# A change to a kernel

A Trainium2 kernel in raw Bass. Each change is traced through the code before it is run; then its result is given, and at the end why.

## The inputs

The reference program's inputs, by name, type and shape:

~~~text
x: float32 [6250, 128]
src: int32 [200000]
dst: int32 [200000]
L0_gnn_kernel: float32 [256, 128]
L0_gnn_bias: float32 [128]
L1_gnn_Wq: float32 [128, 128]
L1_gnn_bq: float32 [128]
L1_gnn_Wk: float32 [128, 128]
L1_gnn_bk: float32 [128]
L1_gnn_Wv: float32 [128, 128]
L1_gnn_bv: float32 [128]
L1_gnn_gamma: float32 [128]
L1_gnn_beta: float32 [128]
~~~

## The kernel

This version passes the check below. Parts that the changes do not touch are left out, as marked.

~~~python
from contextlib import ExitStack
import numpy as np
import concourse.bass as bass
from concourse import mybir
P = 128
FP32 = mybir.dt.float32
BF16 = mybir.dt.bfloat16
I32 = mybir.dt.int32
ALU = mybir.AluOpType
ACT = mybir.ActivationFunctionType
AX = mybir.AxisListType
N_NODES = 6250
N_EDGES = 200000
D = 128
HEADS = 8
HEAD_DIM = D // HEADS
W = D + HEADS
COLS = -(-N_EDGES // P)
SLOTS = COLS * P
FULL_TILES = N_EDGES // P
TAIL_EDGES = N_EDGES - FULL_TILES * P
NODE_TILES = -(-N_NODES // P)
NODE_SLOTS = NODE_TILES * P
LAST_NODES = N_NODES - (NODE_TILES - 1) * P
PAD_SRC = NODE_SLOTS - 1
LO = 64
LO_BITS = LO.bit_length() - 1
HI = NODE_SLOTS // LO
OFF_TABLE = 1 << 20
G = 4
GROUPS = -(-COLS // G)
GA = 12
STEPS_A = -(-COLS // GA)
ROW_GROUPS = 4
ROW_EDGES = ROW_GROUPS * G * P
SCATTER_SEMS = 4
J = 16
BLOCKS = -(-COLS // J)
RING0 = 4
RING1 = 3
NT = 4
NODE_STEPS = -(-NODE_TILES // NT)
CT = 512 // W
CROSS_STEPS = -(-NODE_TILES // CT)
class Count:
    def __init__(self, sem):
        self.sem, self.n = sem, 0
    def inc(self, ins, by=1):
        ins.then_inc(self.sem, by)
        self.n += by
        return self.n
def build(nc, x, src, dst, k0, b0, wq, bq, wk, bk, wv, bv, gamma, beta, out):
    def sb(name, shape, dt):
        return nc.sbuf_tensor(name, shape, dt).__enter__()
    def sbp(phase, name, shape, dt):
        return phase.enter_context(nc.sbuf_tensor(name, shape, dt))
    def sem(name):
        return nc.semaphore(name).__enter__()
    dram = lambda name, shape, dt: nc.dram_tensor(name, shape, dt, kind="Internal").ap()
# ... lines 60 to 66 left out
    bank = [nc.psum_tensor(f"bank{i}", [P, 512], FP32).__enter__() for i in range(8)]
    ident = sb("ident", [P, P], FP32)
# ... lines 69 to 71 left out
    earlier = sb("earlier", [P, G * P], BF16)
    before = sb("before", [HI, HI], FP32)
    ones = sb("ones", [P, P], FP32)
# ... lines 75 to 77 left out
    xs = sb("xs", [P, NODE_TILES, D], FP32)
    hs = sb("hs", [P, NODE_TILES, D], FP32)
    bnd = sb("bnd", [P, 2, NODE_TILES], FP32)
    deg = sb("deg", [P, NODE_TILES], FP32)
    has = sb("has", [P, NODE_TILES], FP32)
    rcnt = sb("rcnt", [P, NODE_TILES], FP32)
    tmpn = sb("tmpn", [P, NODE_TILES], FP32)
    end_i = sb("end_i", [P, NODE_TILES], I32)
    start_i = sb("start_i", [P, NODE_TILES], I32)
    lastn = sb("lastn", [P, NODE_TILES], FP32)
# ... lines 88 to 98 left out
    k0_s = sb("k0_s", [P, 2, D], FP32)
    wn = sb("wn", [P, 3, D], FP32)
    wT = sb("wT", [P, 3, D], FP32)
    brow = sb("brow", [1, 4, D], FP32)
    gam = sb("gam", [P, D], FP32)
    bet = sb("bet", [P, D], FP32)
    s_ld = sem("s_ld")
    s_clr = sem("s_clr")
    s_wl = sem("s_wl")
    s_wt = sem("s_wt")
    s_wTr = sem("s_wTr")
    def after(v, c, n=None):
        v.wait_ge(c.sem, c.n if n is None else n)
    with nc.Block() as block:
        c_pool = Count(sem("s_const"))
        @block.sync
        def _(sp):
            for i, w in enumerate((wq, wk, wv)):
                sp.dma_start(wn[:, i, :], w).then_inc(s_wl, 16)
            sp.dma_start(k0_s[:, :, :], k0.rearrange("(t p) f -> p t f", p=P)).then_inc(s_wl, 16)
            for i, b in enumerate((b0, bq, bk, bv)):
                sp.dma_start(brow[0:1, i, :], b.rearrange("(a n) -> a n", a=1)).then_inc(s_wl, 16)
            for t, b in ((gam, gamma), (bet, beta)):
                sp.dma_start(t[:, :], b.rearrange("(a n) -> a n", a=1).to_broadcast([P, D]))\
                  .then_inc(s_wl, 16)
            sp.wait_ge(s_wl, 16 * 10)
        @block.gpsimd
        def _(g):
            c_pool.inc(g.memset(ident[:, :], 0.0))
            c_pool.inc(g.memset(ones[:, :], 1.0))
            c_pool.inc(g.memset(earlier[:, :], 1.0))
            c_pool.inc(g.memset(before[:, :], 1.0))
            c_pool.inc(g.memset(nxt_i[:, :], -1))
            c_pool.inc(g.iota(iota_free[:, :], pattern=[[1, P]], base=0, channel_multiplier=0,
                              allow_small_or_imprecise_dtypes=True))
            c_pool.inc(g.iota(iota_hi[:, :, :], pattern=[[1, HI], [0, GA]], base=0, channel_multiplier=0,
                              allow_small_or_imprecise_dtypes=True))
            c_pool.inc(g.iota(tile_base[:, :], pattern=[[P, NODE_TILES]], base=0, channel_multiplier=0,
                              allow_small_or_imprecise_dtypes=True))
            after(g, c_pool)
            c_pool.inc(g.affine_select(out=ident[:, :], in_=ident[:, :], compare_op=ALU.not_equal,
                                       fill=1.0, base=0, pattern=[[-1, P]], channel_multiplier=1))
            e = earlier[:, (G - 1) * P:G * P]
            c_pool.inc(g.affine_select(out=e, in_=e, compare_op=ALU.is_gt, fill=0.0, base=0,
                                       pattern=[[-1, P]], channel_multiplier=1))
            c_pool.inc(g.affine_select(out=before[:, :], in_=before[:, :], compare_op=ALU.is_gt,
                                       fill=0.0, base=0, pattern=[[1, HI]], channel_multiplier=-1))
            after(g, c_pool)
            c_pool.inc(g.tensor_copy(identb[:, :], ident[:, :]))
            after(g, c_pool)
# ... lines 149 to 156 left out
    with ExitStack() as phase:
        pairs = sbp(phase, "pairs", [P, COLS, 2], I32)
        nat = sbp(phase, "nat", [P, 2, -(-COLS // P), P], I32)
        natf = sbp(phase, "natf", [P, 2, -(-COLS // P), P], FP32)
        src_f = sbp(phase, "src_f", [P, COLS], FP32)
        part_i = sbp(phase, "part_i", [P, COLS], I32)
        hi_b = sbp(phase, "hi_b", [P, COLS], BF16)
        lo_b = sbp(phase, "lo_b", [P, COLS], BF16)
        within = sbp(phase, "within", [P, COLS], FP32)
# ... lines 166 to 179 left out
        RC = -(-COLS // P)
        tail_rows = FULL_TILES - (RC - 1) * P
        s_nat = sem("s_nat")
        s_clear = sem("s_clear")
        s_natf = sem("s_natf")
        s_tr = sem("s_tr")
        s_trfree = sem("s_trfree")
        s_oha = sem("s_oha")
        s_ha = sem("s_ha")
        s_tot = sem("s_tot")
        s_ro = sem("s_ro")
# ... lines 191 to 211 left out
        with nc.Block() as block:
# ... lines 213 to 249 left out
            def _(v):
                c = Count(sem("s_v1"))
                v.memset(nat[:, 0, :, :], PAD_SRC).then_inc(s_clear, 1)
                v.memset(nat[:, 1, :, :], 0).then_inc(s_clear, 1)
                v.memset(xs[:, NODE_TILES - 1, :], 0.0).then_inc(s_clr, 1)
                v.wait_ge(s_nat, 16 * 6)
                v.wait_ge(s_clear, 2)
                for i in range(2):
                    v.tensor_copy(natf[:, i, :, :], nat[:, i, :, :]).then_inc(s_natf, 1)
                for k in range(2 * RC):
                    i, r = k % 2, k // 2
                    m = min(P, COLS - r * P)
                    v.wait_ge(s_tr, k + 1)
                    t = bank[k % 4][:, 0:m]
                    if i == 0:
                        c.inc(v.tensor_copy(src_f[:, r * P:r * P + m], t))
                    v.tensor_copy(pairs[:, r * P:r * P + m, i], t).then_inc(s_trfree, 1)
                v.wait_ge(s_trfree, 2 * RC)
                c.inc(v.tensor_scalar(out=part_i[:, :], in0=pairs[:, :, 0], scalar1=LO_BITS, scalar2=None,
                                      op0=ALU.arith_shift_right))
                after(v, c)
                c.inc(v.tensor_copy(hi_b[:, :], part_i[:, :]))
                after(v, c)
                c.inc(v.tensor_scalar(out=part_i[:, :], in0=pairs[:, :, 0], scalar1=LO - 1, scalar2=None,
                                      op0=ALU.bitwise_and))
                after(v, c)
                c.inc(v.tensor_copy(lo_b[:, :], part_i[:, :]))
                after(v, c)
                def one_hot(out, numbers, t0, m):
                    n = out.shape[1]
                    return v.tensor_tensor(out=out[:, :, 0:m], in0=iota_hi[:, 0:n, 0:m],
                                           in1=numbers[:, t0:t0 + m].unsqueeze(1).to_broadcast([P, n, m]),
                                           op=ALU.is_equal)
# ... lines 283 to 388 left out
            def _(t):
                for i in range(3):
                    ins = t.transpose(bank[7][:, i * P:(i + 1) * P], wn[:, i, :], ident[:, :])
                ins.then_inc(s_wt, 1)
                for k in range(2 * RC):
                    i, r = k % 2, k // 2
                    m = min(P, COLS - r * P)
                    t.wait_ge(s_natf, 2)
                    if k >= 4:
                        t.wait_ge(s_trfree, k - 3)
                    t.transpose(bank[k % 4][:, 0:m], natf[0:m, i, r, :], ident[0:m, 0:m]).then_inc(s_tr, 1)
                for k in range(STEPS_A):
                    m = min(GA, COLS - k * GA)
                    t.wait_ge(s_oha, 2 * k + 2)
                    for i in range(m):
                        ins = t.matmul(bank[6][0:HI, 0:LO], oh_hi_a[:, k % 2, :, i], oh_lo_a[:, k % 2, :, i],
                                       start=(k == 0 and i == 0), stop=(k * GA + i == COLS - 1))
                    ins.then_inc(s_ha, 1)
                t.wait_ge(s_wTr, 1)
                t.wait_ge(s_tot, 1)
                t.matmul(bank[7][0:HI, 0:1], before[:, :], scan[:, LO - 1:LO], start=True, stop=True)\
                 .then_inc(s_ro, 1)
                def count(g):
                    m = tiles_of(g)
                    t.wait_ge(s_oh, 2 * g + 2)
                    if g >= 2:
                        t.wait_ge(s_ht, g - 1)
                        t.wait_ge(s_tb, g - 1)
                    bb = bank[g % 2][:, :].bitcast(BF16)
                    for i in range(m):
                        ins = t.transpose(bb[0:HI, i * P:(i + 1) * P], oh_hi[:, g % 2, :, i], identb[:, :])
                    ins.then_inc(s_pt, 1)
                    for i in range(m):
                        ins = t.matmul(bank[2 + g % 2][0:HI, 0:LO], oh_hi[:, g % 2, :, i],
                                       oh_lo[:, g % 2, :, i], start=(i == 0), stop=(i == m - 1))
                    ins.then_inc(s_hg, 1)
                count(0)
                for g in range(GROUPS):
                    if g + 1 < GROUPS:
                        count(g + 1)
                    t.wait_ge(s_ht, g + 1)
                    t.wait_ge(s_tb, g)
                    if g >= 2:
                        t.wait_ge(s_pick, g - 1)
                    for i in range(tiles_of(g)):
                        ins = t.matmul(bank[4 + g % 2][:, i * LO:(i + 1) * LO],
                                       oh_hiT[:, g % 2, i * P:(i + 1) * P], table[:, g % 2, :],
                                       start=True, stop=True)
                    ins.then_inc(s_lk, 1)
            @block.scalar
            def _(a):
                a.wait_ge(s_wt, 1)
                a.activation(wT[:, :, :], bank[7][:, 0:3 * P].rearrange("p (a b) -> p a b", b=P), ACT.Copy)\
                 .then_inc(s_wTr, 1)
                for g in range(GROUPS):
                    n = tiles_of(g) * P
                    a.wait_ge(s_pt, g + 1)
                    if g >= 2:
                        a.wait_ge(s_lk, g - 1)
                    a.activation(oh_hiT[:, g % 2, 0:n], bank[g % 2][:, :].bitcast(BF16)[0:HI, 0:n],
                                 ACT.Copy).then_inc(s_ht, 1)
                    if g == 2 * NODE_TILES + 1:
                        a.wait_ge(s_var0, 1)
                        a.activation(rstd[:, :], rstd[:, :], ACT.Sqrt).then_inc(s_root0, 1)
            @block.gpsimd
            def _(g):
                for t in range(COLS):
                    if t % G == 0:
                        g.wait_ge(s_pos, t // G + 1)
                    g.indirect_dma_start(out=sorted_d, out_offset=bass.IndirectOffsetOnAxis(place[:, t:t + 1], 0),
                                         in_=pairs[:, t, :], in_offset=None)\
                     .then_inc(s_sc[t % SCATTER_SEMS], 16)
                for i in range(SCATTER_SEMS):
                    g.wait_ge(s_sc[i], 16 * len(range(i, COLS, SCATTER_SEMS)))
    mine = sb("mine", [P, NODE_TILES, P], FP32)
    s_so = sem("s_so")
    with nc.Block() as block:
        @block.sync
        def _(sp):
            view = sorted_d.rearrange("(p c) k -> p c k", c=COLS)
            with nc.allow_non_contiguous_dma("one element per partition, and bounds by node"):
                sp.dma_start(sed[:, :, :], view).then_inc(s_so, 16)
                sp.dma_start(nxt_i[0:P - 1, :], view[1:P, 0, 0:1]).then_inc(s_so, 16)
                for i in range(2):
                    sp.dma_start(bnd[:, i, :], bounds_d[i, :].rearrange("(n p) -> p n", p=P))\
                      .then_inc(s_so, 16)
        @block.vector
        def _(v):
            c = Count(sem("s_v2"))
            v.wait_ge(s_so, 64)
            c.inc(v.memset(same[:, 0:1], 0.0))
            c.inc(v.tensor_tensor(out=same[:, 1:], in0=sed[:, 1:, 0], in1=sed[:, 0:COLS - 1, 0],
                                  op=ALU.is_equal))
            c.inc(v.tensor_copy(last[:, :], sed[:, COLS - 1, 0:1]))
            c.inc(v.tensor_copy(nxt[:, :], nxt_i[:, :]))
            c.inc(v.tensor_tensor(out=deg[:, :], in0=bnd[:, 1, :], in1=bnd[:, 0, :], op=ALU.subtract))
            after(v, c)
            c.inc(v.tensor_copy(same_i[:, :], same[:, :]))
            c.inc(v.tensor_tensor(out=goes_on[:, :], in0=last[:, :], in1=nxt[:, :], op=ALU.is_equal))
            c.inc(v.tensor_scalar(out=lastn[:, :], in0=tile_base[:, :], scalar1=last[:, 0:1], scalar2=-1.0,
                                  op0=ALU.subtract, op1=ALU.mult))
            c.inc(v.tensor_scalar(out=has[:, :], in0=deg[:, :], scalar1=0.0, scalar2=None, op0=ALU.is_gt))
            c.inc(v.tensor_scalar(out=rcnt[:, :], in0=deg[:, :], scalar1=1.0, scalar2=None, op0=ALU.add))
            c.inc(v.tensor_scalar(out=end_i[:, :], in0=bnd[:, 1, :], scalar1=-1.0, scalar2=0.0,
                                  op0=ALU.add, op1=ALU.max))
            after(v, c)
            c.inc(v.tensor_scalar(out=tmpn[:, :], in0=deg[:, :], scalar1=0.0, scalar2=float(OFF_TABLE),
                                  op0=ALU.is_equal, op1=ALU.mult))
            c.inc(v.reciprocal(out=rcnt[:, :], in_=rcnt[:, :]))
            after(v, c)
            c.inc(v.tensor_tensor(out=start_i[:, :], in0=bnd[:, 0, :], in1=tmpn[:, :], op=ALU.add))
            after(v, c)
    width = lambda b: min(J, COLS - b * J)
    with ExitStack() as phase:
        rows0 = sbp(phase, "rows0", [P, RING0, J, D], FP32)
        s_g = [sem(f"s_g{i}") for i in range(RING0)]
        s_w = [sem(f"s_w{i}") for i in range(RING0)]
        s_run = sem("s_run")
        run_view = run0_d.rearrange("(p c) f -> p c f", c=COLS)
# ... lines 508 to 512 left out
        with nc.Block() as block:
            @block.gpsimd
            def _(g):
                for b in range(BLOCKS):
                    r = b % RING0
                    if b >= RING0:
                        g.wait_ge(s_w[r], 16 * (b // RING0))
                    for j in range(width(b)):
                        g.indirect_dma_start(out=rows0[:, r, j, :], out_offset=None, in_=h_d,
                                             in_offset=bass.IndirectOffsetOnAxis(sed[:, b * J + j, 1:2], 0))\
                         .then_inc(s_g[r], 16)
            @block.vector
            def _(v):
                c = Count(sem("s_v3"))
                for b in range(BLOCKS):
                    r = b % RING0
                    v.wait_ge(s_g[r], need[b])
                    for j in range(width(b)):
                        if b == 0 and j == 0:
                            continue
                        before_row = rows0[:, r, j - 1, :] if j else rows0[:, (b - 1) % RING0, J - 1, :]
                        after(v, c)
                        c.inc(v.scalar_tensor_tensor(out=rows0[:, r, j, :], in0=before_row,
                                                     scalar=same[:, b * J + j:b * J + j + 1],
                                                     in1=rows0[:, r, j, :], op0=ALU.mult, op1=ALU.add))
                    after(v, c)
                    if b < NODE_TILES:
                        c.inc(v.tensor_scalar(out=mine[:, b, :], in0=iota_free[:, :],
                                              scalar1=lastn[:, b:b + 1], scalar2=goes_on[:, 0:1],
                                              op0=ALU.is_equal, op1=ALU.mult))
                    if b == BLOCKS - 1:
                        c.inc(v.tensor_copy(tail0[:, :], rows0[:, r, width(b) - 1, :]))
                        after(v, c)
                    v.sem_inc(s_run, 1)
            @block.sync
            def _(sp):
                for b in range(BLOCKS):
                    r = b % RING0
                    sp.wait_ge(s_run, min(b + 2, BLOCKS))
                    sp.dma_start(run_view[:, b * J:b * J + width(b), :], rows0[:, r, 0:width(b), :])\
                      .then_inc(s_w[r], 16)
                for r in range(RING0):
                    sp.wait_ge(s_w[r], 16 * len(range(r, BLOCKS, RING0)))
    with ExitStack() as phase:
        sums = sbp(phase, "sums", [P, NODE_TILES, D], FP32)
        qs = sbp(phase, "qs", [P, NODE_TILES, D], FP32)
        redT = sbp(phase, "redT", [P, 2, NT * P], FP32)
        hT = sbp(phase, "hT", [P, 2, NT * P], FP32)
        h1T = sbp(phase, "h1T", [P, 2, NT * P], FP32)
        kv_s = sbp(phase, "kv_s", [P, 2, NT, 2 * D], FP32)
        s_e0 = [sem(f"s_e0{k}") for k in range(NODE_STEPS)]
        s_cr = sem("s_cr")
        s_red = sem("s_red")
        s_tt = sem("s_tt")
        s_ev = sem("s_ev")
# ... lines 568 to 574 left out
        s_q = sem("s_q")
        s_qc = sem("s_qc")
        s_kc = sem("s_kc")
        s_kw = [sem(f"s_kw{i}") for i in range(2)]
        s_qw = sem("s_qw")
        s_qsc = sem("s_qsc")
        lot = lambda k: range(k * NT, min((k + 1) * NT, NODE_TILES))
        cut = lambda k: slice(k * NT, min((k + 1) * NT, NODE_TILES))
        nt = lambda k: len(lot(k))
        tiles = lambda b, m: b[:, 0:m * P].rearrange("p (n f) -> p n f", f=D)
        crossb, redb, hb, prodb, h1b, qb = bank[0], bank[1], bank[2], bank[3], bank[4], bank[5]
        kvb = bank[6:8]
        with nc.Block() as block:
            @block.gpsimd
            def _(g):
                for k in range(NODE_STEPS):
                    for n in lot(k):
                        g.indirect_dma_start(out=sums[:, n, :], out_offset=None, in_=run0_d,
                                             in_offset=bass.IndirectOffsetOnAxis(end_i[:, n:n + 1], 0))\
                         .then_inc(s_e0[k], 16)
                for k in range(NODE_STEPS):
                    g.wait_ge(s_e0[k], 16 * nt(k))
                for k in range(NODE_STEPS):
                    g.wait_ge(s_qc, k + 1)
                    for n in lot(k):
                        g.indirect_dma_start(out=run0_d,
                                             out_offset=bass.IndirectOffsetOnAxis(start_i[:, n:n + 1], 0),
                                             in_=qs[:, n, :], in_offset=None, bounds_check=SLOTS - 1,
                                             oob_is_err=False).then_inc(s_qsc, 16)
                g.wait_ge(s_qw, 16)
                g.indirect_dma_start(out=q_first[:, :], out_offset=None, in_=q_d,
                                     in_offset=bass.IndirectOffsetOnAxis(sed[:, 0, 0:1], 0)).then_inc(s_qsc, 16)
                g.wait_ge(s_qsc, 16 * (NODE_TILES + 1))
            @block.vector
            def _(v):
                c = Count(sem("s_v4"))
                def mean(k):
                    v.wait_ge(s_e0[k], 16 * nt(k))
                    v.wait_ge(s_cr, k + 1)
                    for i, n in enumerate(lot(k)):
                        c.inc(v.scalar_tensor_tensor(out=sums[:, n, :], in0=sums[:, n, :],
                                                     scalar=has[:, n:n + 1], in1=crossb[:, i * P:(i + 1) * P],
                                                     op0=ALU.mult, op1=ALU.add))
                    after(v, c)
                    c.inc(v.scalar_tensor_tensor(out=sums[:, cut(k), :], in0=hs[:, cut(k), :], scalar=2.0,
                                                 in1=sums[:, cut(k), :], op0=ALU.mult, op1=ALU.add))
                    after(v, c)
                    for n in lot(k):
                        last_one = v.tensor_scalar(out=sums[:, n, :], in0=sums[:, n, :],
                                                   scalar1=rcnt[:, n:n + 1], scalar2=None, op0=ALU.mult)
                        last_one.then_inc(s_red, 1)
                def add_x(k):
                    v.wait_ge(s_mm, k + 1)
                    v.scalar_tensor_tensor(out=xs[:, cut(k), :], in0=tiles(prodb, nt(k)), scalar=0.0,
                                           in1=xs[:, cut(k), :], op0=ALU.max, op1=ALU.add).then_inc(s_x1, 1)
                    v.wait_ge(s_x1, k + 1)
                    statistics(v, c, xs, lot(k), lambda cut_k: v.tensor_scalar(
                        out=rstd[:, cut_k], in0=mv[:, cut_k, 1], scalar1=1e-5, scalar2=None,
                        op0=ALU.add).then_inc(s_var1, 1))
                def normed(k):
                    v.wait_ge(s_root1, k + 1)
                    c.inc(v.reciprocal(out=rstd[:, cut(k)], in_=rstd[:, cut(k)]))
                    after(v, c)
                    for n in lot(k):
                        c.inc(v.tensor_scalar(out=hs[:, n, :], in0=xs[:, n, :], scalar1=mv[:, n, 0:1],
                                              scalar2=rstd[:, n:n + 1], op0=ALU.subtract, op1=ALU.mult))
                    after(v, c)
                    v.tensor_scalar(out=hs[:, cut(k), :], in0=hs[:, cut(k), :], scalar1=0.0, scalar2=None,
                                    op0=ALU.max).then_inc(s_h1, 1)
                def keep_q(k):
                    v.wait_ge(s_q, k + 1)
                    v.tensor_copy(qs[:, cut(k), :], tiles(qb, nt(k))).then_inc(s_qc, 1)
                for k in range(NODE_STEPS + 4):
                    for lag, stage in ((4, keep_q), (2, normed), (1, add_x), (0, mean)):
                        if 0 <= k - lag < NODE_STEPS:
                            stage(k - lag)
            @block.tensor
            def _(t):
                def layer0(k):
                    if k:
                        t.wait_ge(s_red, k * NT)
                    for i, n in enumerate(lot(k)):
                        ins = t.matmul(crossb[:, i * P:(i + 1) * P], mine[:, n, :], tail0[:, :],
                                       start=True, stop=True)
                    ins.then_inc(s_cr, 1)
                    t.wait_ge(s_red, min((k + 1) * NT, NODE_TILES))
                    if k:
                        t.wait_ge(s_ev, 2 * k)
                    for b, rows in ((redb, sums), (hb, hs)):
                        for i, n in enumerate(lot(k)):
                            ins = t.transpose(b[:, i * P:(i + 1) * P], rows[:, n, :], ident[:, :])
                        ins.then_inc(s_tt, 1)
                    t.wait_ge(s_ev, 2 * k + 2)
                    if k:
                        t.wait_ge(s_x1, k)
                    for i in range(nt(k)):
                        o = prodb[:, i * P:(i + 1) * P]
                        t.matmul(o, redT[:, k % 2, i * P:(i + 1) * P], k0_s[:, 0, :], start=True, stop=False)
                        t.matmul(o, hT[:, k % 2, i * P:(i + 1) * P], k0_s[:, 1, :], start=False, stop=False)
                        ins = t.matmul(o, ones[0:1, :], brow[0:1, 0, :], start=False, stop=True)
                    ins.then_inc(s_mm, 1)
                def project(k):
                    t.wait_ge(s_h1, k + 1)
                    if k:
                        t.wait_ge(s_e1, k)
                    for i, n in enumerate(lot(k)):
                        ins = t.transpose(h1b[:, i * P:(i + 1) * P], hs[:, n, :], ident[:, :])
                    ins.then_inc(s_t1, 1)
                    t.wait_ge(s_e1, k + 1)
                    if k:
                        t.wait_ge(s_qc, k)
                        t.wait_ge(s_kc, 2 * k)
                    for i in range(nt(k)):
                        hx = h1T[:, k % 2, i * P:(i + 1) * P]
                        o = qb[:, i * P:(i + 1) * P]
                        t.matmul(o, hx, wT[:, 0, :], start=True, stop=False)
                        t.matmul(o, ones[0:1, :], brow[0:1, 1, :], start=False, stop=True)
                        o = kvb[i // 2][:, (i % 2) * 2 * D:(i % 2 + 1) * 2 * D]
                        t.matmul(o, hx, wT[:, 1:3, :].rearrange("p a b -> p (a b)"), start=True, stop=False)
                        ins = t.matmul(o, ones[0:1, :], brow[0:1, 2:4, :].rearrange("p a b -> p (a b)"),
                                       start=False, stop=True)
                    ins.then_inc(s_q, 1)
                for k in range(NODE_STEPS + 3):
                    if k < NODE_STEPS:
                        layer0(k)
                    if k >= 3:
                        project(k - 3)
            @block.scalar
            def _(a):
                def copy_means(k):
                    m = nt(k) * P
                    a.wait_ge(s_tt, 2 * k + 1)
                    if k >= 2:
                        a.wait_ge(s_mm, k - 1)
                    a.activation(redT[:, k % 2, 0:m], redb[:, 0:m], ACT.Copy).then_inc(s_ev, 1)
                    a.wait_ge(s_tt, 2 * k + 2)
                    a.activation(hT[:, k % 2, 0:m], hb[:, 0:m], ACT.Copy).then_inc(s_ev, 1)
                def take_root(k):
                    a.wait_ge(s_var1, k + 1)
                    a.activation(rstd[:, cut(k)], rstd[:, cut(k)], ACT.Sqrt).then_inc(s_root1, 1)
                def copy_projections(k):
                    m = nt(k)
                    a.wait_ge(s_t1, k + 1)
                    if k >= 2:
                        a.wait_ge(s_q, k - 1)
                    a.activation(h1T[:, k % 2, 0:m * P], h1b[:, 0:m * P], ACT.Copy).then_inc(s_e1, 1)
                    a.wait_ge(s_q, k + 1)
                    if k >= 2:
                        a.wait_ge(s_kw[k % 2], 16 * (k // 2))
                    for i in range(2):
                        mm = min(2, m - 2 * i)
                        if mm <= 0:
                            a.sem_inc(s_kc, 1)
                            continue
                        a.activation(kv_s[:, k % 2, 2 * i:2 * i + mm, :],
                                     kvb[i][:, 0:mm * 2 * D].rearrange("p (n f) -> p n f", f=2 * D),
                                     ACT.Copy).then_inc(s_kc, 1)
                for k in range(NODE_STEPS + 3):
                    for lag, stage in ((0, copy_means), (1, take_root), (3, copy_projections)):
                        if 0 <= k - lag < NODE_STEPS:
                            stage(k - lag)
            @block.sync
            def _(sp):
                kv_view = kv_d.rearrange("(n p) f -> p n f", p=P)
                for k in range(NODE_STEPS):
                    sp.wait_ge(s_kc, 2 * k + 2)
                    sp.dma_start(kv_view[:, cut(k), :], kv_s[:, k % 2, 0:nt(k), :])\
                      .then_inc(s_kw[k % 2], 16)
                sp.wait_ge(s_qc, NODE_STEPS)
                sp.dma_start(q_d.rearrange("(n p) f -> p n f", p=P), qs[:, :, :]).then_inc(s_qw, 16)
                for i in range(2):
                    sp.wait_ge(s_kw[i], 16 * len(range(i, NODE_STEPS, 2)))
                sp.wait_ge(s_qw, 16)
    with ExitStack() as phase:
        qrow = sbp(phase, "qrow", [P, RING1, J, D], FP32)
        kvrow = sbp(phase, "kvrow", [P, RING1, J, 2 * D], FP32)
        att = sbp(phase, "att", [P, 2, J, HEADS], FP32)
# ... lines 752 to 769 left out
            def _(g):
                for b in range(BLOCKS):
                    r = b % RING1
                    if b >= RING1:
                        g.wait_ge(s_kfree, b - RING1 + 1)
                    for j in range(width(b)):
                        g.indirect_dma_start(out=kvrow[:, r, j, :], out_offset=None, in_=kv_d,
                                             in_offset=bass.IndirectOffsetOnAxis(sed[:, b * J + j, 1:2], 0))\
                         .then_inc(s_gk[r], 16)
# ... lines 779 to 847 left out
            def _(a):
                for b in range(BLOCKS):
                    m = width(b)
                    a.wait_ge(s_att, b + 1)
                    if b >= 2:
                        a.wait_ge(s_w1[b % 2], 16 * (b // 2))
                        a.wait_ge(s_run1, b)
                    a.activation(wrow[:, b % 2, 0:m, D:W], att[:, b % 2, 0:m, :], ACT.Exp,
                                 scale=float(HEAD_DIM) ** -0.5).then_inc(s_exp, 1)
            @block.sync
            def _(sp):
                def load(b):
                    r = b % RING1
                    if b >= RING1:
                        sp.wait_ge(s_qfree, b - RING1 + 1)
                        sp.wait_ge(s_att, b - RING1 + 1)
                    sp.dma_start(qrow[:, r, 0:width(b), :], q_view[:, b * J:b * J + width(b), :])\
                      .then_inc(s_ql[r], 16)
                for b in range(RING1 - 1):
                    load(b)
                for b in range(BLOCKS):
                    if b + RING1 - 1 < BLOCKS:
                        load(b + RING1 - 1)
                    sp.wait_ge(s_run1, b + 1)
                    sp.dma_start(w_view[:, b * J:b * J + width(b), :], wrow[:, b % 2, 0:width(b), :])\
                      .then_inc(s_w1[b % 2], 16)
                for i in range(2):
                    sp.wait_ge(s_w1[i], 16 * len(range(i, BLOCKS, 2)))
# ... lines 876 to 890 left out
            def _(g):
                for k in range(CROSS_STEPS):
                    for n in lot1(k):
                        g.indirect_dma_start(out=sums1[:, n, :], out_offset=None, in_=run1_d,
                                             in_offset=bass.IndirectOffsetOnAxis(end_i[:, n:n + 1], 0))\
                         .then_inc(s_e[k], 16)
            @block.tensor
            def _(t):
                for k in range(CROSS_STEPS):
                    if k >= 8:
                        t.wait_ge(s_a1, k - 7)
                    for i, n in enumerate(lot1(k)):
                        ins = t.matmul(bank[k % 8][:, i * W:(i + 1) * W], mine[:, n, :], tail1[:, :],
                                       start=True, stop=True)
                    ins.then_inc(s_c1, 1)
            @block.scalar
            def _(a):
                for k in range(CROSS_STEPS):
                    a.wait_ge(s_var2, k + 1)
                    a.activation(rstd[:, cut1(k)], rstd[:, cut1(k)], ACT.Sqrt).then_inc(s_root2, 1)
# ... lines 911 to 956 left out
            def _(sp):
                body = out[0:(NODE_TILES - 1) * P, :].rearrange("(n p) f -> p n f", p=P)
                for k in range(CROSS_STEPS):
                    sp.wait_ge(s_fin, min((k + 1) * CT, NODE_TILES))
                    n0, n1 = k * CT, min((k + 1) * CT, NODE_TILES - 1)
                    if n1 > n0:
                        sp.dma_start(body[:, n0:n1, :], o1[:, n0:n1, :]).then_inc(s_out, 16)
                sp.dma_start(out[(NODE_TILES - 1) * P:N_NODES, :], o1[0:LAST_NODES, NODE_TILES - 1, :])\
                  .then_inc(s_out, 16)
                sp.wait_ge(s_out, 16 * (-(-(NODE_TILES - 1) // CT) + 1))
_INS = ['x', 'src', 'dst', 'L0_gnn_kernel', 'L0_gnn_bias', 'L1_gnn_Wq', 'L1_gnn_bq', 'L1_gnn_Wk',
        'L1_gnn_bk', 'L1_gnn_Wv', 'L1_gnn_bv', 'L1_gnn_gamma', 'L1_gnn_beta']
def kernel(**inputs):
# ... lines 970 to 973 left out
    for name in _INS:
        a = np.ascontiguousarray(inputs[name])
        arrays[f"in_{name}"] = a
        args.append(nc.dram_tensor(f"in_{name}", a.shape, mybir.dt.from_np(a.dtype), kind="ExternalInput").ap())
    out = nc.dram_tensor("out", (N_NODES, D), FP32, kind="ExternalOutput").ap()
# ... lines 979 to 982 left out
~~~

## The check

Each version is built for the chip and then run in the instruction-level simulator with its race detector on. The run must end, and the outputs must be finite and agree with the reference within bounds. A version can fail by a data race, a semaphore race, a deadlock, NaN or inf, wrong values, a read of memory that it has not written, or a refusal by the build. The simulator fills memory that was never written with NaN and refuses most reads of bytes that still belong to an earlier tile. The race detector takes semaphore waits and drains, with what follows from them, as order. Queue order serves between TensorE's matmuls and transposes, except in the row-tile case below; on another engine it does not order a compute instruction's write after an earlier compute instruction's read, whatever the distance. It also counts as data races, when nothing orders them, two engines on one PSUM bank and 32-partition quadrant, reads included; two matmuls from different row tiles of one tiling mode into one bank and quadrant; and two Pool instructions in which different Q7 cores both read or both write the same 16 partitions, the cores being counted from each operand's start partition. A wait on an engine's compute instruction covers its earlier compute instructions. Most reads of SBUF or PSUM bytes last written under another tensor's name are refused, padding included.

## Change 1, to the kernel above

~~~diff
--- before.py
+++ after.py
@@ -81,6 +81,7 @@
     deg = sb("deg", [P, NODE_TILES], FP32)
     has = sb("has", [P, NODE_TILES], FP32)
     rcnt = sb("rcnt", [P, NODE_TILES], FP32)
+    rcnt2 = sb("rcnt2", [P, NODE_TILES], FP32)
     tmpn = sb("tmpn", [P, NODE_TILES], FP32)
     end_i = sb("end_i", [P, NODE_TILES], I32)
     start_i = sb("start_i", [P, NODE_TILES], I32)
@@ -99,7 +100,7 @@
     k0_s = sb("k0_s", [P, 2, D], FP32)
     wn = sb("wn", [P, 3, D], FP32)
     wT = sb("wT", [P, 3, D], FP32)
-    brow = sb("brow", [1, 4, D], FP32)
+    bias = sb("bias", [P, 4, D], FP32)
     gam = sb("gam", [P, D], FP32)
     bet = sb("bet", [P, D], FP32)
     s_ld = sem("s_ld")
@@ -117,7 +118,8 @@
                 sp.dma_start(wn[:, i, :], w).then_inc(s_wl, 16)
             sp.dma_start(k0_s[:, :, :], k0.rearrange("(t p) f -> p t f", p=P)).then_inc(s_wl, 16)
             for i, b in enumerate((b0, bq, bk, bv)):
-                sp.dma_start(brow[0:1, i, :], b.rearrange("(a n) -> a n", a=1)).then_inc(s_wl, 16)
+                sp.dma_start(bias[:, i, :], b.rearrange("(a n) -> a n", a=1).to_broadcast([P, D]))\
+                  .then_inc(s_wl, 16)
             for t, b in ((gam, gamma), (bet, beta)):
                 sp.dma_start(t[:, :], b.rearrange("(a n) -> a n", a=1).to_broadcast([P, D]))\
                   .then_inc(s_wl, 16)
@@ -159,7 +161,8 @@
         nat = sbp(phase, "nat", [P, 2, -(-COLS // P), P], I32)
         natf = sbp(phase, "natf", [P, 2, -(-COLS // P), P], FP32)
         src_f = sbp(phase, "src_f", [P, COLS], FP32)
-        part_i = sbp(phase, "part_i", [P, COLS], I32)
+        src_i = sbp(phase, "src_i", [P, COLS], I32)
+        hi_i = sbp(phase, "hi_i", [P, COLS], I32)
         hi_b = sbp(phase, "hi_b", [P, COLS], BF16)
         lo_b = sbp(phase, "lo_b", [P, COLS], BF16)
         within = sbp(phase, "within", [P, COLS], FP32)
@@ -184,6 +187,7 @@
         s_natf = sem("s_natf")
         s_tr = sem("s_tr")
         s_trfree = sem("s_trfree")
+        s_pairs = sem("s_pairs")
         s_oha = sem("s_oha")
         s_ha = sem("s_ha")
         s_tot = sem("s_tot")
@@ -256,24 +260,22 @@
                 v.wait_ge(s_clear, 2)
                 for i in range(2):
                     v.tensor_copy(natf[:, i, :, :], nat[:, i, :, :]).then_inc(s_natf, 1)
-                for k in range(2 * RC):
-                    i, r = k % 2, k // 2
+                for r in range(RC):
                     m = min(P, COLS - r * P)
-                    v.wait_ge(s_tr, k + 1)
-                    t = bank[k % 4][:, 0:m]
-                    if i == 0:
-                        c.inc(v.tensor_copy(src_f[:, r * P:r * P + m], t))
-                    v.tensor_copy(pairs[:, r * P:r * P + m, i], t).then_inc(s_trfree, 1)
-                v.wait_ge(s_trfree, 2 * RC)
-                c.inc(v.tensor_scalar(out=part_i[:, :], in0=pairs[:, :, 0], scalar1=LO_BITS, scalar2=None,
+                    v.wait_ge(s_tr, r + 1)
+                    c.inc(v.tensor_copy(src_f[:, r * P:r * P + m], bank[r % 4][:, 0:m]))
+                    after(v, c)
+                    v.sem_inc(s_trfree, 1)
+                c.inc(v.tensor_copy(src_i[:, :], src_f[:, :]))
+                after(v, c)
+                c.inc(v.tensor_scalar(out=hi_i[:, :], in0=src_i[:, :], scalar1=LO_BITS, scalar2=None,
                                       op0=ALU.arith_shift_right))
                 after(v, c)
-                c.inc(v.tensor_copy(hi_b[:, :], part_i[:, :]))
+                c.inc(v.tensor_scalar(out=src_i[:, :], in0=src_i[:, :], scalar1=LO - 1, scalar2=None,
+                                      op0=ALU.bitwise_and))
+                c.inc(v.tensor_copy(hi_b[:, :], hi_i[:, :]))
                 after(v, c)
-                c.inc(v.tensor_scalar(out=part_i[:, :], in0=pairs[:, :, 0], scalar1=LO - 1, scalar2=None,
-                                      op0=ALU.bitwise_and))
-                after(v, c)
-                c.inc(v.tensor_copy(lo_b[:, :], part_i[:, :]))
+                c.inc(v.tensor_copy(lo_b[:, :], src_i[:, :]))
                 after(v, c)
                 def one_hot(out, numbers, t0, m):
                     n = out.shape[1]
@@ -391,11 +393,12 @@
                     ins = t.transpose(bank[7][:, i * P:(i + 1) * P], wn[:, i, :], ident[:, :])
                 ins.then_inc(s_wt, 1)
                 for k in range(2 * RC):
-                    i, r = k % 2, k // 2
+                    i, r = k // RC, k % RC
                     m = min(P, COLS - r * P)
-                    t.wait_ge(s_natf, 2)
+                    t.wait_ge(s_natf, i + 1)
                     if k >= 4:
-                        t.wait_ge(s_trfree, k - 3)
+                        t.wait_ge(s_pairs, k - 3)
+                        t.wait_ge(s_trfree, min(k - 3, RC))
                     t.transpose(bank[k % 4][:, 0:m], natf[0:m, i, r, :], ident[0:m, 0:m]).then_inc(s_tr, 1)
                 for k in range(STEPS_A):
                     m = min(GA, COLS - k * GA)
@@ -440,6 +443,12 @@
                 a.wait_ge(s_wt, 1)
                 a.activation(wT[:, :, :], bank[7][:, 0:3 * P].rearrange("p (a b) -> p a b", b=P), ACT.Copy)\
                  .then_inc(s_wTr, 1)
+                for k in range(2 * RC):
+                    i, r = k // RC, k % RC
+                    m = min(P, COLS - r * P)
+                    a.wait_ge(s_tr, k + 1)
+                    a.activation(pairs[:, r * P:r * P + m, i], bank[k % 4][:, 0:m], ACT.Copy)\
+                     .then_inc(s_pairs, 1)
                 for g in range(GROUPS):
                     n = tiles_of(g) * P
                     a.wait_ge(s_pt, g + 1)
@@ -453,6 +462,8 @@
             @block.gpsimd
             def _(g):
                 for t in range(COLS):
+                    if t == 0:
+                        g.wait_ge(s_pairs, 2 * RC)
                     if t % G == 0:
                         g.wait_ge(s_pos, t // G + 1)
                     g.indirect_dma_start(out=sorted_d, out_offset=bass.IndirectOffsetOnAxis(place[:, t:t + 1], 0),
@@ -461,6 +472,8 @@
                 for i in range(SCATTER_SEMS):
                     g.wait_ge(s_sc[i], 16 * len(range(i, COLS, SCATTER_SEMS)))
     mine = sb("mine", [P, NODE_TILES, P], FP32)
+    layer0 = ExitStack()
+    own = sbp(layer0, "own", [P, NODE_TILES, D], FP32)
     s_so = sem("s_so")
     with nc.Block() as block:
         @block.sync
@@ -496,11 +509,17 @@
                                   op0=ALU.is_equal, op1=ALU.mult))
             c.inc(v.reciprocal(out=rcnt[:, :], in_=rcnt[:, :]))
             after(v, c)
+            c.inc(v.tensor_scalar(out=rcnt2[:, :], in0=rcnt[:, :], scalar1=2.0, scalar2=None, op0=ALU.mult))
             c.inc(v.tensor_tensor(out=start_i[:, :], in0=bnd[:, 0, :], in1=tmpn[:, :], op=ALU.add))
             after(v, c)
     width = lambda b: min(J, COLS - b * J)
     with ExitStack() as phase:
         rows0 = sbp(phase, "rows0", [P, RING0, J, D], FP32)
+        h0T = sbp(phase, "h0T", [P, 2, P], FP32)
+        s_ht0 = sem("s_ht0")
+        s_hc0 = sem("s_hc0")
+        s_hk = sem("s_hk")
+        s_own = sem("s_own")
         s_g = [sem(f"s_g{i}") for i in range(RING0)]
         s_w = [sem(f"s_w{i}") for i in range(RING0)]
         s_run = sem("s_run")
@@ -540,10 +559,35 @@
                         c.inc(v.tensor_scalar(out=mine[:, b, :], in0=iota_free[:, :],
                                               scalar1=lastn[:, b:b + 1], scalar2=goes_on[:, 0:1],
                                               op0=ALU.is_equal, op1=ALU.mult))
+                        v.wait_ge(s_hk, b + 1)
+                        c.inc(v.tensor_tensor(out=own[:, b, :], in0=bank[2 + b % 2][:, D:2 * D],
+                                              in1=bias[:, 0, :], op=ALU.add))
+                        after(v, c)
+                        v.scalar_tensor_tensor(out=own[:, b, :], in0=bank[2 + b % 2][:, 0:D],
+                                               scalar=rcnt2[:, b:b + 1], in1=own[:, b, :],
+                                               op0=ALU.mult, op1=ALU.add).then_inc(s_own, 1)
                     if b == BLOCKS - 1:
                         c.inc(v.tensor_copy(tail0[:, :], rows0[:, r, width(b) - 1, :]))
                         after(v, c)
                     v.sem_inc(s_run, 1)
+            @block.tensor
+            def _(t):
+                for n in range(NODE_TILES):
+                    if n >= 2:
+                        t.wait_ge(s_hc0, n - 1)
+                        t.wait_ge(s_own, n - 1)
+                    t.transpose(bank[n % 2][:, 0:P], hs[:, n, :], ident[:, :]).then_inc(s_ht0, 1)
+                    t.wait_ge(s_hc0, n + 1)
+                    t.matmul(bank[2 + n % 2][:, 0:2 * D], h0T[:, n % 2, :],
+                             k0_s[:, :, :].rearrange("p a b -> p (a b)"), start=True, stop=True)\
+                     .then_inc(s_hk, 1)
+            @block.scalar
+            def _(a):
+                for n in range(NODE_TILES):
+                    a.wait_ge(s_ht0, n + 1)
+                    if n >= 2:
+                        a.wait_ge(s_hk, n - 1)
+                    a.activation(h0T[:, n % 2, :], bank[n % 2][:, 0:P], ACT.Copy).then_inc(s_hc0, 1)
             @block.sync
             def _(sp):
                 for b in range(BLOCKS):
@@ -556,8 +600,7 @@
     with ExitStack() as phase:
         sums = sbp(phase, "sums", [P, NODE_TILES, D], FP32)
         qs = sbp(phase, "qs", [P, NODE_TILES, D], FP32)
-        redT = sbp(phase, "redT", [P, 2, NT * P], FP32)
-        hT = sbp(phase, "hT", [P, 2, NT * P], FP32)
+        sumT = sbp(phase, "sumT", [P, 2, NT * P], FP32)
         h1T = sbp(phase, "h1T", [P, 2, NT * P], FP32)
         kv_s = sbp(phase, "kv_s", [P, 2, NT, 2 * D], FP32)
         s_e0 = [sem(f"s_e0{k}") for k in range(NODE_STEPS)]
@@ -582,7 +625,7 @@
         cut = lambda k: slice(k * NT, min((k + 1) * NT, NODE_TILES))
         nt = lambda k: len(lot(k))
         tiles = lambda b, m: b[:, 0:m * P].rearrange("p (n f) -> p n f", f=D)
-        crossb, redb, hb, prodb, h1b, qb = bank[0], bank[1], bank[2], bank[3], bank[4], bank[5]
+        crossb, sumb, prodb, h1b, qb = bank[0], bank[1], bank[3], bank[4], bank[5]
         kvb = bank[6:8]
         with nc.Block() as block:
             @block.gpsimd
@@ -608,24 +651,21 @@
             @block.vector
             def _(v):
                 c = Count(sem("s_v4"))
-                def mean(k):
+                def total(k):
                     v.wait_ge(s_e0[k], 16 * nt(k))
                     v.wait_ge(s_cr, k + 1)
                     for i, n in enumerate(lot(k)):
-                        c.inc(v.scalar_tensor_tensor(out=sums[:, n, :], in0=sums[:, n, :],
-                                                     scalar=has[:, n:n + 1], in1=crossb[:, i * P:(i + 1) * P],
-                                                     op0=ALU.mult, op1=ALU.add))
-                    after(v, c)
-                    c.inc(v.scalar_tensor_tensor(out=sums[:, cut(k), :], in0=hs[:, cut(k), :], scalar=2.0,
-                                                 in1=sums[:, cut(k), :], op0=ALU.mult, op1=ALU.add))
-                    after(v, c)
-                    for n in lot(k):
-                        last_one = v.tensor_scalar(out=sums[:, n, :], in0=sums[:, n, :],
-                                                   scalar1=rcnt[:, n:n + 1], scalar2=None, op0=ALU.mult)
-                        last_one.then_inc(s_red, 1)
+                        v.scalar_tensor_tensor(out=sums[:, n, :], in0=sums[:, n, :],
+                                               scalar=has[:, n:n + 1], in1=crossb[:, i * P:(i + 1) * P],
+                                               op0=ALU.mult, op1=ALU.add).then_inc(s_red, 1)
                 def add_x(k):
                     v.wait_ge(s_mm, k + 1)
-                    v.scalar_tensor_tensor(out=xs[:, cut(k), :], in0=tiles(prodb, nt(k)), scalar=0.0,
+                    for i, n in enumerate(lot(k)):
+                        c.inc(v.scalar_tensor_tensor(out=own[:, n, :], in0=prodb[:, i * P:(i + 1) * P],
+                                                     scalar=rcnt[:, n:n + 1], in1=own[:, n, :],
+                                                     op0=ALU.mult, op1=ALU.add))
+                    after(v, c)
+                    v.scalar_tensor_tensor(out=xs[:, cut(k), :], in0=own[:, cut(k), :], scalar=0.0,
                                            in1=xs[:, cut(k), :], op0=ALU.max, op1=ALU.add).then_inc(s_x1, 1)
                     v.wait_ge(s_x1, k + 1)
                     statistics(v, c, xs, lot(k), lambda cut_k: v.tensor_scalar(
@@ -641,11 +681,25 @@
                     after(v, c)
                     v.tensor_scalar(out=hs[:, cut(k), :], in0=hs[:, cut(k), :], scalar1=0.0, scalar2=None,
                                     op0=ALU.max).then_inc(s_h1, 1)
-                def keep_q(k):
+                def keep_projections(k):
                     v.wait_ge(s_q, k + 1)
-                    v.tensor_copy(qs[:, cut(k), :], tiles(qb, nt(k))).then_inc(s_qc, 1)
+                    if k >= 2:
+                        v.wait_ge(s_kw[k % 2], 16 * (k // 2))
+                    m = nt(k)
+                    wide = lambda b: b.to_broadcast([P, m, b.shape[2]])
+                    v.tensor_tensor(out=qs[:, cut(k), :], in0=tiles(qb, m), in1=wide(bias[:, 1:2, :]),
+                                    op=ALU.add).then_inc(s_qc, 1)
+                    for i in range(2):
+                        m = min(2, nt(k) - 2 * i)
+                        if m <= 0:
+                            v.sem_inc(s_kc, 1)
+                            continue
+                        v.tensor_tensor(out=kv_s[:, k % 2, 2 * i:2 * i + m, :],
+                                        in0=kvb[i][:, 0:m * 2 * D].rearrange("p (n f) -> p n f", f=2 * D),
+                                        in1=wide(bias[:, 2:4, :].rearrange("p a b -> p (a b)").unsqueeze(1)),
+                                        op=ALU.add).then_inc(s_kc, 1)
                 for k in range(NODE_STEPS + 4):
-                    for lag, stage in ((4, keep_q), (2, normed), (1, add_x), (0, mean)):
+                    for lag, stage in ((4, keep_projections), (2, normed), (1, add_x), (0, total)):
                         if 0 <= k - lag < NODE_STEPS:
                             stage(k - lag)
             @block.tensor
@@ -659,19 +713,16 @@
                     ins.then_inc(s_cr, 1)
                     t.wait_ge(s_red, min((k + 1) * NT, NODE_TILES))
                     if k:
-                        t.wait_ge(s_ev, 2 * k)
-                    for b, rows in ((redb, sums), (hb, hs)):
-                        for i, n in enumerate(lot(k)):
-                            ins = t.transpose(b[:, i * P:(i + 1) * P], rows[:, n, :], ident[:, :])
-                        ins.then_inc(s_tt, 1)
-                    t.wait_ge(s_ev, 2 * k + 2)
+                        t.wait_ge(s_ev, k)
+                    for i, n in enumerate(lot(k)):
+                        ins = t.transpose(sumb[:, i * P:(i + 1) * P], sums[:, n, :], ident[:, :])
+                    ins.then_inc(s_tt, 1)
+                    t.wait_ge(s_ev, k + 1)
                     if k:
                         t.wait_ge(s_x1, k)
                     for i in range(nt(k)):
-                        o = prodb[:, i * P:(i + 1) * P]
-                        t.matmul(o, redT[:, k % 2, i * P:(i + 1) * P], k0_s[:, 0, :], start=True, stop=False)
-                        t.matmul(o, hT[:, k % 2, i * P:(i + 1) * P], k0_s[:, 1, :], start=False, stop=False)
-                        ins = t.matmul(o, ones[0:1, :], brow[0:1, 0, :], start=False, stop=True)
+                        ins = t.matmul(prodb[:, i * P:(i + 1) * P], sumT[:, k % 2, i * P:(i + 1) * P],
+                                       k0_s[:, 0, :], start=True, stop=True)
                     ins.then_inc(s_mm, 1)
                 def project(k):
                     t.wait_ge(s_h1, k + 1)
@@ -687,12 +738,10 @@
                     for i in range(nt(k)):
                         hx = h1T[:, k % 2, i * P:(i + 1) * P]
                         o = qb[:, i * P:(i + 1) * P]
-                        t.matmul(o, hx, wT[:, 0, :], start=True, stop=False)
-                        t.matmul(o, ones[0:1, :], brow[0:1, 1, :], start=False, stop=True)
+                        t.matmul(o, hx, wT[:, 0, :], start=True, stop=True)
                         o = kvb[i // 2][:, (i % 2) * 2 * D:(i % 2 + 1) * 2 * D]
-                        t.matmul(o, hx, wT[:, 1:3, :].rearrange("p a b -> p (a b)"), start=True, stop=False)
-                        ins = t.matmul(o, ones[0:1, :], brow[0:1, 2:4, :].rearrange("p a b -> p (a b)"),
-                                       start=False, stop=True)
+                        ins = t.matmul(o, hx, wT[:, 1:3, :].rearrange("p a b -> p (a b)"),
+                                       start=True, stop=True)
                     ins.then_inc(s_q, 1)
                 for k in range(NODE_STEPS + 3):
                     if k < NODE_STEPS:
@@ -701,36 +750,23 @@
                         project(k - 3)
             @block.scalar
             def _(a):
-                def copy_means(k):
+                def copy_sums(k):
                     m = nt(k) * P
-                    a.wait_ge(s_tt, 2 * k + 1)
+                    a.wait_ge(s_tt, k + 1)
                     if k >= 2:
                         a.wait_ge(s_mm, k - 1)
-                    a.activation(redT[:, k % 2, 0:m], redb[:, 0:m], ACT.Copy).then_inc(s_ev, 1)
-                    a.wait_ge(s_tt, 2 * k + 2)
-                    a.activation(hT[:, k % 2, 0:m], hb[:, 0:m], ACT.Copy).then_inc(s_ev, 1)
+                    a.activation(sumT[:, k % 2, 0:m], sumb[:, 0:m], ACT.Copy).then_inc(s_ev, 1)
                 def take_root(k):
                     a.wait_ge(s_var1, k + 1)
                     a.activation(rstd[:, cut(k)], rstd[:, cut(k)], ACT.Sqrt).then_inc(s_root1, 1)
-                def copy_projections(k):
+                def copy_h(k):
                     m = nt(k)
                     a.wait_ge(s_t1, k + 1)
                     if k >= 2:
                         a.wait_ge(s_q, k - 1)
                     a.activation(h1T[:, k % 2, 0:m * P], h1b[:, 0:m * P], ACT.Copy).then_inc(s_e1, 1)
-                    a.wait_ge(s_q, k + 1)
-                    if k >= 2:
-                        a.wait_ge(s_kw[k % 2], 16 * (k // 2))
-                    for i in range(2):
-                        mm = min(2, m - 2 * i)
-                        if mm <= 0:
-                            a.sem_inc(s_kc, 1)
-                            continue
-                        a.activation(kv_s[:, k % 2, 2 * i:2 * i + mm, :],
-                                     kvb[i][:, 0:mm * 2 * D].rearrange("p (n f) -> p n f", f=2 * D),
-                                     ACT.Copy).then_inc(s_kc, 1)
                 for k in range(NODE_STEPS + 3):
-                    for lag, stage in ((0, copy_means), (1, take_root), (3, copy_projections)):
+                    for lag, stage in ((0, copy_sums), (1, take_root), (3, copy_h)):
                         if 0 <= k - lag < NODE_STEPS:
                             stage(k - lag)
             @block.sync
@@ -745,6 +781,7 @@
                 for i in range(2):
                     sp.wait_ge(s_kw[i], 16 * len(range(i, NODE_STEPS, 2)))
                 sp.wait_ge(s_qw, 16)
+    layer0.close()
     with ExitStack() as phase:
         qrow = sbp(phase, "qrow", [P, RING1, J, D], FP32)
         kvrow = sbp(phase, "kvrow", [P, RING1, J, 2 * D], FP32)
~~~

### Trace

1. Hunks in order.
- `rcnt2` is added, [P, 49] FP32.
- `brow` [1,4,D] becomes `bias` [P,4,D], loaded by broadcast DMA on `s_wl`.
- `part_i` becomes `src_i` and `hi_i`; semaphore `s_pairs` is added.
- The vector loop over `2 * RC` becomes one over `RC`: it copies `bank[r % 4]` to `src_f`, then does a `sem_inc` of `s_trfree`. The shift and the mask now work from `src_i`.
- The TensorE loop takes `i, r = k // RC, k % RC` and waits on `s_natf`, `s_pairs`, `s_trfree`.
- ScalarE gains a loop that copies `bank[k % 4]` to `pairs`; Pool waits for `s_pairs`.
- `own` is added under the stack `layer0`.
- The rows0 block gains TensorE and ScalarE streams on banks 0 to 3, plus vector work on `own`.
- The layer 0 phase loses `redT`, `hT`, the bias matmuls and ScalarE's projection copies. It gains `sumT`, `total` and `keep_projections`.
- `layer0.close()` follows that phase.

2. Loads. The sync engine still issues 3 + 1 + 4 + 2 = 10 DMAs and waits for `16 * 10`. The four `bias` rows cover all 128 partitions, in the broadcast form that `gam` uses. Every later reader is in a later block than this wait, so `bias` is written before its first read.

3. Transposes in phase 1, with COLS = 1563 and RC = 13. TensorE runs k = 0..25; k = 0..12 is source (i = 0), k = 13..25 is destination (i = 1). The transpose for k goes to `bank[k % 4]` and increments `s_tr` to k + 1. For k = 4 it waits for `s_pairs` ≥ 1 and `s_trfree` ≥ 1, so both consumers of bank 0 have finished before bank 0 is overwritten. For k = 16 the waits are `s_pairs` ≥ 13 and `s_trfree` ≥ 13. For k = 25 they are 22 and 13. The write after the reads is covered on every trip, and there is no deadlock here: ScalarE's loop waits for `s_tr` alone, and the vector loop for `s_tr` and its own earlier copies.

4. How do the two consumers of a source bank stand to each other? Vector, at r = 0: `v.wait_ge(s_tr, r + 1)`, then `v.tensor_copy(src_f[...], bank[r % 4][:, 0:m])`. This reads bank 0, columns 0 to 127, all four quadrants. ScalarE, at k = 0: `a.wait_ge(s_tr, k + 1)`, then `a.activation(pairs[:, r * P:r * P + m, i], bank[k % 4][:, 0:m], ACT.Copy)`. This reads the same bank, the same columns and the same quadrants.

Both are released by the same `s_tr` ≥ 1. ScalarE's loop names neither `s_trfree` nor the vector's `c`. The vector loop does not name `s_pairs`.

5. Could an indirect chain order them? ScalarE first waits for `s_wt` and copies bank 7, which says nothing about the vector engine's later copy at r = 0. The vector copy at r = 0 depends on `s_tr` ≥ 1, not on any ScalarE result. TensorE joins the two only afterwards, at k = 4, which bounds the distance between them but does not order them. So at r = 0 the reads are unordered in both directions.

A middle trip, r = 6: the transpose goes to bank 2 after `s_pairs` ≥ 3 and `s_trfree` ≥ 3, then both engines wait for `s_tr` ≥ 7 and read bank 2 side by side. The last source trip, r = 12, is on bank 0 with m = 1563 − 1536 = 27, with the same pair of readers. From k = 13 on, only ScalarE reads, so the pairing ends there.

The Trainium skill's PSUM page states that any two engines among TensorE, ScalarE and VectorE on one bank and quadrant collide, a ScalarE read against a VectorE read included, and that colliding reads mostly return wrong data. The check counts this as a data race. In the earlier code both copies stood on the vector engine's queue, so no second engine was in the bank. This is a fault on every run of the detector.

6. The remainder of phase 1. `src_i` is copied from `src_f` after `after(v, c)` of the last trip. `hi_i` is read from `src_i` and waited for before the mask overwrites `src_i`. `lo_b` is read after the next wait. Node numbers are exact in fp32. The Pool scatter waits for `s_pairs` ≥ 26 before it reads `pairs`. The lines of `locate` and `one_hots` are left out.

7. The rows0 block. For n ≥ 2 TensorE waits for `s_hc0` ≥ n − 1 and `s_own` ≥ n − 1, so bank n % 2 and bank 2 + n % 2 are free of tile n − 2. ScalarE waits for `s_hk` ≥ n − 1 before rewriting `h0T[:, n % 2, :]`. Vector waits for `s_hk` ≥ b + 1 before reading bank 2 + b % 2, and TensorE's next matmul goes to the other bank of the pair. Here one engine at a time holds a bank. Each vector instruction has one PSUM tensor input, which is legal. `own` is written before it is read, with `after(v, c)` between. 49 tiles fit into 98 blocks, so the streams end.

8. Algebra. `own` = h·K0b + b0 + 2·rcnt·(h·K0a), and `add_x` adds rcnt·(sums·K0a). This equals the old product of the mean, since scaling a row commutes with the matmul.

9. Layer 0 phase. `s_tt` and `s_ev` now count once per k, and the waits `k + 1` and `k` match. `keep_projections` waits for `s_q` and, from k = 2, for `s_kw[k % 2]` ≥ 16 · (k // 2). TensorE waits for `s_qc` and `s_kc` before reusing banks 5 to 7. At k = 12 one tile is left, so i = 1 takes the `sem_inc`, and the sync wait of 26 is met. Space: `own` adds 25088 bytes while `redT` and `hT` give back 8192 and `sumT` takes 4096. That makes 91648 for the phase with `own`, below the 92160 of `qrow`, `kvrow` and two-slot `wrow` (17408) and `att` put together, which are allocated after `layer0.close()`.

10. Ranking. The only fault found is the pair of reads in steps 4 and 5, and it comes early, at the first source transpose. No ordering closes it on any schedule. The forecast is that the race detector reports ScalarE and VectorE in one PSUM bank and quadrant.

Verdict before the run: it fails with a data race (chance of passing: 4 in 100).

### Result

The version failed with a data race.

~~~text
PsumBankConflict: PSUM bank conflict (core 0): Activation READ(bank0) and the earlier DVE READ(bank0) both use PSUM bank 0, partitions 0-31, and nothing orders them: the earlier instruction is DVE instruction #6 and engine Activation is only synchronized with DVE instructions through #4.
Prior Instruction I-319 : DVE TensorCopy wait:S[s_tr]>=1 out=[dt.float32@src_f_set:[[1563, 128], [1, 128]]] in=[dt.float32@bank0_set:[[512, 128], [1, 128]]]  update:S[s_v1]++1
Current Instruction I-17524 : ACT Activation wait:S[s_tr]>=1 out=[dt.int32@pairs_set:[[3126, 128], [2, 128]]] in=[dt.float32@bank0_set:[[512, 128], [1, 128]], 0, 1, 0] func=ActivationFunctionType.Copy  update:S[s_pairs]++1
~~~

## Trying a fix

Steps 4 and 5 found this: DVE #6 and the Activation both read bank 0 after `s_tr` ≥ 1. ScalarE needs `s_trfree`. Step 3 missed that `count(0)` and `count(1)` rewrite banks 0 to 3 without waiting for ScalarE's last four copies; `s_pairs` ≥ 26 covers them.

~~~diff
--- before.py
+++ after.py
@@ -426,4 +426,5 @@
                                        oh_lo[:, g % 2, :, i], start=(i == 0), stop=(i == m - 1))
                     ins.then_inc(s_hg, 1)
+                t.wait_ge(s_pairs, 2 * RC)
                 count(0)
                 for g in range(GROUPS):
@@ -448,4 +449,5 @@
                     m = min(P, COLS - r * P)
                     a.wait_ge(s_tr, k + 1)
+                    a.wait_ge(s_trfree, min(k + 1, RC))
                     a.activation(pairs[:, r * P:r * P + m, i], bank[k % 4][:, 0:m], ACT.Copy)\
                      .then_inc(s_pairs, 1)
~~~

`s_trfree` ≥ r + 1 follows the vector copy of trip r, so ScalarE enters a source bank only afterwards. TensorE already waits for both readers before reusing it, and now for all 26 copies before `count(0)`. No cycle arises: the vector trips need only `s_tr`, and ScalarE's copies precede its group loop. What remains is a left-out reader of `pairs` or a later fault in the layer 0 rewrite. Chance of passing: 85 in 100.

The patched version passed the check.

The run confirms that the patched version passes the check; it was not run on a chip. The `s_trfree` wait cures the reported fault and gives up the overlap of the two reads of a source bank. No run tested the `s_pairs` hunk alone. "The vector trips need only `s_tr`" is too strong: each also does `after(v, c)`, and from r = 4 on `s_tr` rests on `s_pairs` ≥ r − 3. Those copies come earlier, so no cycle arises.

## Why change 1 failed

The deciding rule is that two engines may not use one PSUM bank and quadrant unordered, reads included; it stands in the check and in the Trainium skill's PSUM page. Before the change both copies of a bank stood on the vector engine, so no second reader could collide there. On a chip the fault is harmful where the two reads overlap in time: the skill page measured ScalarE-read against VectorE-read as a hardware error with mostly wrong data. This kernel on a chip: not run.

The trace in hindsight. Steps 4 and 5 decided it. Step 10, "The only fault found", left out a second one that the code shows: TensorE's last `s_pairs` wait is 22, at k = 25, so ScalarE's reads for k = 22..25 (banks 2, 3, 0, 1) are unordered with `count(0)` and `count(1)`, which come before the first `s_ht` wait. The lines that raise `s_oh` and `s_tot` are left out, but none of them can wait for `s_pairs`, since the change adds that semaphore and every line of it that names `s_pairs` is printed. Before the change, the vector engine's `v.wait_ge(s_trfree, 2 * RC)` came ahead of the one-hots and covered them. In the patched version `t.wait_ge(s_pairs, 2 * RC)` does so. No run showed that race by itself. Step 6 left `locate` and `one_hots` open; the run of the patched version reports no fault there.

To carry over. When a change moves one of two copies out of a PSUM bank to another engine, check that the two readers are ordered against each other where they share a bank and a 32-partition quadrant, and that every later writer there is ordered after the new engine's last reads.
